# A change to a kernel

A Trainium2 kernel in raw Bass. Each change is traced through the code before it is run; then its result is given, and at the end why.

## The inputs

From the reference program:

~~~python
kernel_name = 'mk_gnn_preln_d4_gnn_r8_776d1c'
~~~

The reference program's inputs, by name, type and shape:

~~~text
x: float32 [12500, 128]
src: int32 [200000]
dst: int32 [200000]
edge_attr_128: float32 [200000, 128]
edge_attr_3: float32 [200000, 3]
edge_type_8: int32 [200000]
edge_weight: float32 [200000]
L0_gnn_bases: float32 [4, 128, 128]
L0_gnn_w_comp: float32 [8, 4]
L1_gnn_W_up0: float32 [32, 32]
L1_gnn_W_up1: float32 [32, 32]
L1_gnn_mlp_w0: float32 [8, 64]
L1_gnn_mlp_b0: float32 [64]
L1_gnn_mlp_w1: float32 [64, 64]
L1_gnn_mlp_b1: float32 [64]
L1_gnn_mlp_w2: float32 [64, 128]
L1_gnn_mlp_b2: float32 [128]
L1_gnn_W_out0: float32 [64, 32]
L1_gnn_W_out1: float32 [64, 32]
L2_gnn_Wl: float32 [128, 128]
L2_gnn_bl: float32 [128]
L2_gnn_W0: float32 [128, 128]
L2_gnn_b0: float32 [128]
L2_gnn_W2: float32 [128, 128]
L2_gnn_b2: float32 [128]
L2_gnn_gamma: float32 [128]
L2_gnn_beta: float32 [128]
L3_gnn_W1: float32 [128, 128]
L3_gnn_b1: float32 [128]
L3_gnn_W2: float32 [128, 128]
L3_gnn_b2: float32 [128]
~~~

## The kernel

This version passes the check below. Parts that the changes do not touch are left out, as marked.

~~~python
import concourse.bass as bass
from concourse import mybir
from contextlib import ExitStack
P = 128
NODES = 12500
EDGES = 200000
FEAT = 128
RELS = 8
BASES = 4
MUL = 32
CENTERS = 8
GT = 8
IG = 4
IT = GT * IG
ITS = -(-EDGES // (P * IT))
GROUPS = ITS * IG
# ... lines 17 to 23 stand in the diff
EPS = 1e-5
# ... lines 25 to 31 stand in the diff
           ident=128, mb0=1, mb1=1, cb0=1, ncen=1, rowm=3, rowno=1, eps=1)
EARLY = dict(bases=BASES * 128, wcomp=RELS * BASES, w0=128, w0t=128, b2a=128, b2b=128, kvec=KV, iota=128, before=128)
def offsets(table):
    at, out = 0, {}
    for name, n in table.items():
        out[name] = (at, at + n)
        at += n
# ... lines 39 to 45 stand in the diff
    i32 = mybir.dt.int32
    ALU = mybir.AluOpType
# ... lines 48 to 50 left out
    ds = bass.ds
# ... lines 52 to 60 left out
    accs = [nc.dram_tensor(f"acc{c}", [NP, FEAT], fp32).ap() for c in range(COPIES)]
    ctx = ExitStack()
    with ctx:
        def sb(name, shape, dt=fp32):
            return ctx.enter_context(nc.sbuf_tensor(name, shape, dt))
        def sem(name):
            return ctx.enter_context(nc.semaphore(name))
        X = sb("X", [P, NB, FEAT])
        A0 = sb("A0", [P, NP])
        A1 = sb("A1", [P, NP])
        WORK = sb("WORK", [P, 9568])
        R = sb("R", [P, RES_N])
# ... lines 73 to 78 left out
        DEG = sb("DEG", [P, 2, NB])
# ... lines 80 to 84 left out
        BANK = [ctx.enter_context(nc.psum_tensor(f"BANK{b}", [P, 512], fp32)) for b in range(8)]
        def res(name, rows=P):
            a, b = RES_AT[name]
            return R[0:rows, a:b]
        def work(at, n, rows=P):
            return WORK[0:rows, at:at + n]
        def early_w(name, rows=P):
# ... lines 92 to 117 left out
        pick = A0[:, 4352:6400].rearrange("p (s n) -> p s n", s=2)
        same = A0[:, 6400:8448].rearrange("p (s t e) -> p s t e", s=2, t=GT)
        hs2 = A0[:, 8448:9472].rearrange("p (s n) -> p s n", s=2)
# ... lines 121 to 139 stand in the diff
        kcmp = work(9100, KV)
        b2f = work(9264, 128)
        A1b = A1[:, :].bitcast(bf16)
# ... lines 143 to 178 left out
        oh_ready, hist_mm, deg_ok, deg_zero = (sem(n) for n in ("oh_ready", "hist_mm", "deg_ok", "deg_zero"))
# ... lines 180 to 198 left out
        part_in = [sem(f"part_in{s}") for s in range(2)]
# ... lines 200 to 202 left out
        staged, projected, added, stats = (sem(n) for n in ("staged", "projected", "added", "stats"))
        s_var, s_sd, s_norm = sem("s_var"), sem("s_sd"), sem("s_norm")
        hrow_ok, turned, ht_ok, made, row_ok = (sem(n) for n in ("hrow_ok", "turned", "ht_ok", "made", "row_ok"))
        made0, row0_a, row0_v = sem("made0"), sem("row0_a"), sem("row0_v")
        normed, affine, keep_ok = sem("normed"), sem("affine"), sem("keep_ok")
        fin = sem("fin")
# ... lines 209 to 215 stand in the diff
        credits += [(s, 4) for s in aggs.values()] + [(s, 2) for s in acc_done.values()] + [(s, 8) for s in msg_ok]
        block = ctx.enter_context(nc.Block())
        def rounds(eng):
            eng.wait_ge(s_nr, 1)
# ... lines 220 to 238 stand in the diff
        ROWS = (1, 2, 3, 4, 5)
        @block.sync
        def _(sp):
            sp.dma_start(dst_i, dst).then_inc(s_dst, 16)
            sp.dma_start(work(EARLY_FROM, EARLY_N), early).then_inc(s_early, 16)
# ... lines 244 to 256 left out
            with sp.Fori(0, NB // 2) as i:
                for s in range(2):
                    sp.wait_ge(row0_a, 2 * i + s + 3)
                    sp.wait_ge(row0_v, 2 * i + s + 3)
                    sp.dma_start(tab0_v[ds(2 * i + s, 1)].rearrange("b p f -> (b p) f"), t0row[:, s])\
                      .then_inc(row_out[s], 16)
# ... lines 263 to 273 stand in the diff
                else:
# ... lines 275 to 278 left out
            def index_pass(p):
                with sp.Fori(0, nr) as r:
                    with sp.Fori(0, ITS) as i:
# ... lines 282 to 295 left out
                        if p == 0:
                            sp.wait_ge(y_ok, n + 1)
                            sp.dma_start(y_d[ds(i, 1)].rearrange("a p t -> (a p) t"), vbuf.rearrange("p t c -> p (t c)"))\
                              .then_inc(y_out, 16)
# ... lines 300 to 306 stand in the diff
            sp.wait_ge(s_sidx, 1)
# ... lines 308 to 314 stand in the diff
            apart(sp)
# ... lines 316 to 329 left out
            for acc in accs:
                sp.dma_start(acc.rearrange("(p b) f -> p (b f)", p=P), A0[:, :]).then_inc(zero_out, 16)
# ... lines 332 to 338 stand in the diff
                apart(sp)
                with sp.Fori(0, ITS) as i:
                    n = r * ITS + i
                    for j in range(IG):
# ... lines 343 to 353 left out
                        sp.dma_start(drow[0:W, k], drow_d[ds(4 * i + j, 1), :].to_broadcast([W, GT * P])).then_inc(rbf_in[k], 16)
# ... lines 355 to 358 left out
                                         .rearrange("a p t -> (a p) t")).then_inc(idx_in[h], 16)
# ... lines 360 to 379 stand in the diff
            pool.partition_all_reduce(base, gmin, P, MAX).then_inc(s_gall, 1)
# ... lines 381 to 386 left out
            def scatter_pass():
                def turn2(n, is_first):
                    for j in range(IG):
                        if j % 2 == 0:
                            pool.wait_ge(idx_in[j // 2], 16 * (2 * ITS * nr + n + 1))
                        for t in range(GT):
# ... lines 393 to 402 left out
                            pool.indirect_dma_start(accs[c], bass.IndirectOffsetOnAxis(IDX[:, j // 2, col:col + 1], 0),
                                                    ring[:, j, t, :], None, compute_op=ALU.add).then_inc(scat[c], 16)
                with pool.Fori(0, nr) as r:
# ... lines 406 to 408 left out
                    for c in range(COPIES):
# ... lines 410 to 416 stand in the diff
                    scatter_pass()
                    pool.wait_ge(projected, 2 + units_before(4, SUMS))
                    pool.memset(A0[:, :], 0.0).then_inc(s_zero0[3], 1)
# ... lines 420 to 445 left out
        def _(act):
            act.dma_start(R[:, :], resident).then_inc(s_res, 16)
            act.wait_ge(s_res, 16)
            def root(which):
                act.wait_ge(s_var, which + 1)
                nc.scalar.activation(rstd, var, ACT.Sqrt, bias=res("eps")).then_inc(s_sd, 1)
            def degree_roots(k):
                act.wait_ge(s_deg, k + 1)
# ... lines 454 to 480 stand in the diff
                with act.Fori(0, ITS) as i:
# ... lines 482 to 488 left out
                    nc.scalar.activation(ebuf, ebuf, ACT.Exp, scale=-0.5).then_inc(exp_ok, 1)
            act.wait_ge(acc_done[0], 2 + GROUPS * nr)
            stage_sums(1)
            degree_roots(0)
# ... lines 493 to 505 stand in the diff
                    for j in range(IG):
# ... lines 507 to 509 left out
                        nc.scalar.activation(h1, BANK[0][:, :], ACT.Silu, bias=res("mb0")).then_inc(h1_ok, 1)
# ... lines 511 to 525 left out
            def copy_sums(n, j, m, s):
# ... lines 527 to 529 left out
                nc.scalar.activation(ring[:, j, 4 * s:4 * s + 4, :].rearrange("p t f -> p (t f)"), BANK[6 + s][:, :],
# ... lines 531 to 537 stand in the diff
                        if q + 1 < 2 * IG or not is_last:
# ... lines 539 to 543 left out
                n0 = r * ITS
                silu2(8 * n0, 0)
                with act.Fori(0, ITS - 1) as i:
                    turn2(n0 + i, False)
# ... lines 548 to 569 stand in the diff
                    degree_roots(1)
                stage_sums(p + 1)
        @block.vector
        def _(v):
            done = [0]
            def step(ins):
                done[0] += 1
                ins.then_inc(chain, 1)
                v.wait_ge(chain, done[0])
# ... lines 579 to 625 left out
            for k, name in enumerate(("b2a", "b2b")):
# ... lines 627 to 633 left out
                step(v.tensor_copy(B2S[:, k, :], b2f))
            step(v.tensor_scalar(res("ew"), res("ew"), float(CENTERS) ** 0.5, None, ALU.mult))
            v.tensor_scalar(res("woa")[32:64, :], res("woa")[32:64, :], 3.0 ** -0.5, None, ALU.mult).then_inc(s_ew, 1)
# ... lines 637 to 643 stand in the diff
                step(v.tensor_tensor(dif, dif, dif, ALU.mult))
                step(v.tensor_scalar(dif, dif, 0.25, None, ALU.mult))
                v.scalar_tensor_tensor(out=var, in0=var, scalar=1.0 / FEAT, in1=dif, op0=ALU.mult, op1=ALU.add)\
                 .then_inc(s_var, 1)
                v.wait_ge(s_sd, which + 1)
                step(v.reciprocal(rstd, rstd))
# ... lines 650 to 656 stand in the diff
            def x_block(c):
                return X[:, ds(c, 1), :].rearrange("p b f -> p (b f)")
            def split_bits(ints, part, bits):
                step(v.tensor_scalar(part, ints, P - 1, None, ALU.bitwise_and))
                step(v.tensor_copy(bits[:, 0], part))
                step(v.tensor_scalar(part, ints, 7, None, ALU.logical_shift_right))
                step(v.tensor_copy(bits[:, 1], part))
            split_bits(srcs_i, part_i, src_bits)
# ... lines 665 to 687 stand in the diff
                v.wait_ge(vec_in, 16 * (n + 1))
                v.tensor_tensor(vsq, vbuf, vbuf, ALU.mult).then_inc(y_step, 1)
                v.wait_ge(y_step, 4 * n + 1)
                v.tensor_reduce(vlen, vsq, AX.X, ALU.add).then_inc(y_step, 1)
# ... lines 692 to 710 left out
            def select(p, i, j, g):
# ... lines 712 to 715 left out
                at = sel[:, j % 2]
# ... lines 717 to 732 left out
            def move_windows(p, r):
                v.wait_ge(sel_ready[p], GROUPS * (r + 1))
                v.tensor_scalar(DREL[:, :], DREL[:, :], float(W), None, ALU.subtract).then_inc(moved[p], 1)
                v.tensor_scalar(ADDR[:, :], ADDR[:, :], float(W), float(ADDR_MAX), ALU.add, ALU.min).then_inc(moved[p], 1)
            def reset_windows(p):
                v.wait_ge(moved[p], 2 * nr + 1)
                step(v.tensor_scalar(DREL[:, :], DREL[:, :], NRW[:, 0:1], None, ALU.add))
# ... lines 740 to 745 stand in the diff
                    apart(v)
                    if p in COUNTED:
                        before = COUNTED.index(p) * nr
                        v.wait_ge(deg_ok, GROUPS * (before + r) + 1)
# ... lines 750 to 753 left out
                    with v.Fori(0, ITS) as i:
                        n = r * ITS + i
                        for j in range(IG):
# ... lines 757 to 761 left out
                            if p in COUNTED:
# ... lines 763 to 765 left out
                                for k, (at, wide) in enumerate(((0, P), (P, NB))):
                                    last = v.tensor_tensor(oh[:, :, at:at + wide],
# ... lines 768 to 771 left out
                            if p == 0:
                                v.wait_ge(srow0_in[j % 2], 16 * (2 * n + j // 2 + 1))
                                for t in range(GT):
                                    tile = GT * (4 * i + j) + t
                                    last = v.scalar_tensor_tensor(
# ... lines 777 to 781 left out
                            if p in COUNTED:
                                v.wait_ge(hist_mm, c + 2)
                                v.wait_ge(deg_ok, c + 1)
                                v.tensor_tensor(deg, deg, BANK[6][:, 0:NB], ALU.add).then_inc(deg_ok, 1)
                            if j:
                                accumulate(p, i, j - 1, g - 1)
                        accumulate(p, i, IG - 1, 4 * n + IG - 1)
# ... lines 789 to 806 stand in the diff
                v.wait_ge(deg_ok, (k + 1) * (GROUPS * nr) + 1)
                v.tensor_scalar(DEG[:, k], DEG[:, k], 1.0, None, ALU.max).then_inc(s_deg, 1)
            def invert_roots(k):
                v.wait_ge(s_degr, k + 1)
                step(v.reciprocal(DEG[:, k], DEG[:, k]))
# ... lines 812 to 818 left out
            invert_roots(0)
            finish_stats(1)
            A1r = A1[:, :].rearrange("p (b f) -> p b f", f=FEAT)
# ... lines 822 to 833 stand in the diff
            def messages1(i, j, s, m):
                h, t0 = j // 2, GT * (j % 2) + 4 * s
                w4 = BANK[2 + s][:, :].rearrange("p (t k m) -> p t k m", t=4, k=4)
                rows = ring[:, j, 4 * s:4 * s + 4, :]
# ... lines 838 to 852 left out
                v.tensor_tensor(ubuf, ubuf, m2[:, :, 2], ALU.add).then_inc(s_u, 1)
                v.wait_ge(s_scal, m + 1)
                v.tensor_tensor(m1, scal.unsqueeze(2).to_broadcast([P, 4, 3, 32]), y, ALU.mult)
                v.wait_ge(s_u, 2 * m + 2)
# ... lines 857 to 863 stand in the diff
            with v.Fori(0, nr) as r:
# ... lines 865 to 883 left out
            reset_windows(1)
# ... lines 885 to 890 stand in the diff
            def pick_rows(n, j):
# ... lines 892 to 895 left out
            def same_source(n, j):
# ... lines 897 to 900 left out
                for t in range(GT):
                    c = GT * j + t
                    last = v.tensor_scalar(same[:, j % 2, t, :], srow[:, j % 2, P * t:P * t + P], srcc[:, c:c + 1], None,
                                           ALU.is_equal)
                last.then_inc(same_ok, 1)
            with v.Fori(0, nr) as r:
# ... lines 907 to 923 left out
                n0 = r * ITS
# ... lines 925 to 930 left out
                v.tensor_scalar(NODE[:, :], NODE[:, :], float(W), None, ALU.add).then_inc(moved[2], 1)
# ... lines 932 to 997 stand in the diff
            ident = res("ident")
            pe.wait_ge(s_early, 16)
            mm(BANK[7][:, 0:128], early_w("w0"), early_w("w0t"), start=True, stop=True).then_inc(s_cmm, 1)
            nr = rounds(pe)
            pe.wait_ge(s_res, 16)
# ... lines 1003 to 1020 stand in the diff
            def plain_pass(p):
                with pe.Fori(0, nr) as r:
                    with pe.Fori(0, ITS) as i:
                        n = r * ITS + i
                        for j in range(IG):
                            g = 4 * n + j
                            if p in COUNTED:
                                c = COUNTED.index(p) * GROUPS * nr + g
                                pe.wait_ge(oh_ready, c + 1)
                                pe.wait_ge(deg_ok, c + 1)
                                for t in range(GT):
                                    last = mm(BANK[6][:, 0:NB], oh[:, t, 0:P], oh[:, t, P:P + NB],
                                              start=(t == 0), stop=(t == GT - 1))
                                last.then_inc(hist_mm, 1)
                            pe.wait_ge(sel_ready[p], g + 1)
                            pe.wait_ge(acc_done[p], g + 1)
                            pe.wait_ge(rows_in[p][j], 16 * GT * (n + 1))
                            for t in range(GT):
                                last = mm(BANK[4 + j % 2][:, 0:W], ring[:, j, t, :], sel[:, j % 2, t, :],
# ... lines 1040 to 1073 stand in the diff
            project(1)
            table(1, res("wup"))
# ... lines 1076 to 1087 left out
            def weights1(g, s):
# ... lines 1089 to 1092 left out
                for t in range(4):
                    to = BANK[2 + s][:, 128 * t:128 * t + 128]
                    mm(to, h2[:, 128 * t:128 * t + 128], res("w2p")[:, 128 * s:128 * s + 128], start=True, stop=False)
                    last = bias_mm(to, 0)
                last.then_inc(w_mm, 1)
            def sums1(j, g, s):
# ... lines 1099 to 1103 left out
                for a in range(2):
                    for t in range(4):
                        last = mm(BANK[4 + 2 * a + j % 2][:, 0:W], msg1[:, s, t, 128 * a:128 * a + 128],
# ... lines 1107 to 1212 left out
    res = np.zeros((P, RES_N), np.float32)
    early = np.zeros((P, EARLY_N), np.float32)
    def put(name, value, rows=slice(None)):
        lo, hi = RES_AT[name]
# ... lines 1217 to 1222 left out
    woa, wob = np.zeros((P, 128), np.float32), np.zeros((P, 128), np.float32)
# ... lines 1224 to 1257 left out
        lo, hi = EARLY_AT[name]
# ... lines 1259 to 1284 left out
~~~

## The check

Each version is built for the chip and then run in the instruction-level simulator with its race detector on. The run must end, and the outputs must be finite and agree with the reference within bounds. A version can fail by a data race, a semaphore race, a deadlock, NaN or inf, wrong values, a read of memory that it has not written, or a refusal by the build. The simulator fills memory that was never written with NaN and refuses most reads of bytes that still belong to an earlier tile. The race detector takes semaphore waits and drains, with what follows from them, as order. Queue order serves between TensorE's matmuls and transposes, except in the row-tile case below; on another engine it does not order a compute instruction's write after an earlier compute instruction's read, whatever the distance. It also counts as data races, when nothing orders them, two engines on one PSUM bank and 32-partition quadrant, reads included; two matmuls from different row tiles of one tiling mode into one bank and quadrant; and two Pool instructions in which different Q7 cores both read or both write the same 16 partitions, the cores being counted from each operand's start partition. A wait on an engine's compute instruction covers its earlier compute instructions. Most reads of SBUF or PSUM bytes last written under another tensor's name are refused, padding included.

## Change 1, to the kernel above

~~~diff
--- before.py
+++ after.py
@@ -17,7 +17,9 @@
 TILES = GROUPS * GT
 W = 80
 UNITS = 25
-NB = 4 * UNITS
+UB = 4
+UN = UB * P
+NB = UB * UNITS
 NP = NB * P
 KV = -(-NP // W)
 ADDR_MAX = NP - W
@@ -25,7 +27,6 @@
 COPIES = 4
 SPARE = NP - P
 LIN = GROUPS // 2
-LASTU = 2 * UNITS
 X_PARTS = ((0, 24), (24, 52), (52, 76), (76, NB))
 RES = dict(wup=128, woa=128, wob=128, ew=IG * 128, w1b=128, w2p=256, w2t=128, wlt=128,
            bl=128, gamma=128, beta=128, g1=128, g2=128, gb1=128, gb2=128,
@@ -39,7 +40,7 @@
     return out, at
 RES_AT, RES_N = offsets(RES)
 EARLY_AT, EARLY_N = offsets(EARLY)
-EARLY_FROM = 5120
+EARLY_FROM = 3072
 def gnn_kernel(nc, x, src, dst, srcl, dstl, etype, eweight, radii, evec, rbf, resident, early, out):
     fp32 = mybir.dt.float32
     bf16 = mybir.dt.bfloat16
@@ -121,19 +122,19 @@
         mout = A0[:, 9472:10496].rearrange("p (s n) -> p s n", s=2)
         msg2 = A0[:, 10496:11520].rearrange("p (s t f) -> p s t f", s=2, t=4)
         srcc = A0[:, 11520:11552].bitcast(i32)
-        parts = A0[:, 0:2048].rearrange("p (s c n) -> p s c n", s=2, c=COPIES)
-        stage = work(0, 1024).rearrange("p (s a n) -> p s a n", s=2, a=2)
-        hrow = work(1024, 512).rearrange("p (s b f) -> p s b f", s=2, b=2)
-        hT = work(1536, 512).rearrange("p (s b f) -> p s b f", s=2, b=2)
-        trow = work(2048, 512).rearrange("p (s b f) -> p s b f", s=2, b=2)
-        stat = work(2560, 6 * NB).rearrange("p (b c) -> p b c", c=6)
-        rstd = work(3160, NB)
-        nmr = work(3260, NB)
-        mean = work(3360, NB)
-        var = work(3460, NB)
-        dif = work(3560, NB)
-        t0row = work(6656, 2048).rearrange("p (s n) -> p s n", s=2)
-        wall = work(3712, RELS * 128)
+        parts = A0[:, 0:2 * COPIES * UN].rearrange("p (s c n) -> p s c n", s=2, c=COPIES)
+        stage = work(0, 4 * UN).rearrange("p (s a n) -> p s a n", s=2, a=2)
+        hrow = work(2048, 2 * UN).rearrange("p (s b f) -> p s b f", s=2, b=UB)
+        hT = work(3072, 2 * UN).rearrange("p (s b f) -> p s b f", s=2, b=UB)
+        trow = work(4096, 2 * UN).rearrange("p (s b f) -> p s b f", s=2, b=UB)
+        stat = work(5120, 6 * NB).rearrange("p (b c) -> p b c", c=6)
+        rstd = work(5720, NB)
+        nmr = work(5820, NB)
+        mean = work(5920, NB)
+        var = work(6020, NB)
+        dif = work(6120, NB)
+        t0row = work(7264, 2048).rearrange("p (s n) -> p s n", s=2)
+        wall = work(6220, RELS * 128)
         gmin = work(8704, GROUPS)
         base = work(8900, GROUPS)
         dmax = work(9096, 2)
@@ -209,7 +210,7 @@
         row_out = [sem(f"row_out{s}") for s in range(2)]
         carried = sem("carried")
         credits = [(staged, 2), (projected, 2), (added, 2), (hrow_ok, 2), (turned, 2), (ht_ok, 2), (made, 2),
-                   (row_ok, 2), (made0, 3), (row0_a, 2), (row0_v, 2), (hist_mm, 1), (deg_ok, 1),
+                   (row_ok, 2), (made0, UB + 1), (row0_a, 2), (row0_v, 2), (hist_mm, 1), (deg_ok, 1),
                    (h1_mm, 1), (h1_ok, 1), (h2_mm, 1), (h2_ok, 1), (w_mm, 1), (c_mm, 4), (c_ok, 2), (m_mm, 2),
                    (same0_ok, 2), (rows_mm, 4), (same_ok, 3), (m_cp, 2), (comb_mm, 4), (scat_ok, 2), (ring_free, IG - 1)]
         credits += [(s, 1) for s in moved + row_out + [y_out, emb_out, emb_ok]]
@@ -220,19 +221,27 @@
             return eng.value_load(NRI[0:1, 0:1], min_val=1, max_val=KV + 1)
         def apart(eng):
             eng.sem_inc(carried, 1)
-        def stored(k):
-            return 1 + (16 * (NB // 2 + UNITS * (k - 1)) if k else 0)
+        def stored(k, s):
+            tables = sum(UNITS // 2 + (s == (j + 1) % 2) for j in range(1, k))
+            return 1 + (16 * (NB // 2 + tables) if k else 0)
+        def slot(k, s):
+            return (s + k + 1) % 2
+        def turn_slot(k, s):
+            return (s + k) % 2
+        def each_unit(eng, body):
+            with eng.Fori(0, UNITS // 2) as i:
+                for s in range(2):
+                    body(2 * i + s, s)
+            body(UNITS - 1, 0)
         def one_ahead(eng, first, second):
             first(0, 0)
-            with eng.Fori(0, UNITS - 1) as i:
+            with eng.Fori(0, UNITS // 2) as i:
                 for s in range(2):
                     first(2 * i + s + 1, 1 - s)
                     second(2 * i + s, s)
-            first(LASTU - 1, 1)
-            second(LASTU - 2, 0)
-            second(LASTU - 1, 1)
+            second(UNITS - 1, 0)
         def units_before(k, stages):
-            return LASTU * sum(1 for j in stages if j < k)
+            return UNITS * sum(1 for j in stages if j < k)
         SUMS = (1, 2, 3, 4, 5)
         STAGED = (1, 2, 4, 5)
         HROWS = (0, 1, 2)
@@ -263,11 +272,11 @@
             nr = rounds(sp)
             def store_rows(k, table):
                 view = table.rearrange("(b p) f -> b p f", p=P)
-                with sp.Fori(0, UNITS) as i:
-                    for s in range(2):
-                        sp.wait_ge(row_ok, units_before(k, ROWS) + 2 * i + s + 3)
-                        sp.dma_start(view[ds(4 * i + 2 * s, 2)].rearrange("b p f -> p b f"), trow[:, s])\
-                          .then_inc(row_out[s], 16)
+                def store(u, s):
+                    s = slot(k, s)
+                    sp.wait_ge(row_ok, units_before(k, ROWS) + u + 3)
+                    sp.dma_start(view[ds(UB * u, UB)].rearrange("b p f -> p b f"), trow[:, s]).then_inc(row_out[s], 16)
+                each_unit(sp, store)
             def load_indices(p, h, i, n):
                 if p == 1:
                     sp.wait_ge(msg_ok[0], 8 * n + 4 * h + 4)
@@ -300,7 +309,7 @@
                             sp.wait_ge(emb_ok, n + 2)
                             sp.dma_start(emb_d[ds(i, 1)].rearrange("a q n -> (a q) n"), ebuf).then_inc(emb_out, 16)
             for s in range(2):
-                sp.wait_ge(row_out[s], stored(1))
+                sp.wait_ge(row_out[s], stored(1, s))
             sp.wait_ge(s_idx0, 16)
             sp.wait_ge(s_rows_out, 32)
             index_pass(0)
@@ -308,7 +317,7 @@
             sp.dma_start(sidx.rearrange("i p t -> p i t"), sidx_i.rearrange("p (i t) -> p i t", t=IT)).then_inc(s_sidx_out, 16)
             store_rows(1, tabs[1])
             for s in range(2):
-                sp.wait_ge(row_out[s], stored(2))
+                sp.wait_ge(row_out[s], stored(2, s))
             sp.wait_ge(y_out, 16 * ITS * nr + 1)
             apart(sp)
             sp.wait_ge(emb_out, 16 * ITS * nr + 1)
@@ -332,7 +341,7 @@
             store_rows(2, tabs[2])
             sp.wait_ge(zero_out, 16 * COPIES)
             for s in range(2):
-                sp.wait_ge(row_out[s], stored(3))
+                sp.wait_ge(row_out[s], stored(3, s))
             sp.dma_start(dsts_i, dst).then_inc(s_dsts, 16)
             with sp.Fori(0, nr) as r:
                 sp.wait_ge(moved[2], 2 * r + 1)
@@ -360,20 +369,21 @@
             for c in range(COPIES):
                 sp.wait_ge(scat[c], 16 * 2 * GROUPS * nr)
                 apart(sp)
-            with sp.Fori(0, UNITS) as i:
-                for s in range(2):
-                    sp.wait_ge(projected, units_before(3, SUMS) + 2 * i + s + 1)
-                    for c, acc in enumerate(accs):
-                        sp.dma_start(parts[:, s, c, :].rearrange("p (b f) -> p b f", b=2),
-                                     acc.rearrange("(b p) f -> b p f", p=P)[ds(4 * i + 2 * s, 2)]
-                                     .rearrange("b p f -> p b f")).then_inc(part_in[s], 16)
+            def load_parts(u, s):
+                s = slot(3, s)
+                sp.wait_ge(projected, units_before(3, SUMS) + u + 1)
+                for c, acc in enumerate(accs):
+                    sp.dma_start(parts[:, s, c, :].rearrange("p (b f) -> p b f", b=UB),
+                                 acc.rearrange("(b p) f -> b p f", p=P)[ds(UB * u, UB)]
+                                 .rearrange("b p f -> p b f")).then_inc(part_in[s], 16)
+            each_unit(sp, load_parts)
             store_rows(3, tabs[3])
             index_pass(3)
             store_rows(4, tabs[4])
             index_pass(4)
             store_rows(5, out)
             for s in range(2):
-                sp.wait_ge(row_out[s], stored(6))
+                sp.wait_ge(row_out[s], stored(6, s))
         @block.gpsimd
         def _(pool):
             pool.wait_ge(s_gmin, 1)
@@ -410,7 +420,7 @@
                         pool.wait_ge(scat[c], 16 * 2 * GROUPS * (r + 1))
             for p in range(5):
                 for s in range(2):
-                    pool.wait_ge(row_out[s], stored(p + 1))
+                    pool.wait_ge(row_out[s], stored(p + 1, s))
                 if p == 2:
                     pool.wait_ge(zero_out, 16 * COPIES)
                     pool.wait_ge(s_sidx_out, 16)
@@ -454,27 +464,26 @@
                 nc.scalar.activation(DEG[:, k], DEG[:, k], ACT.Sqrt).then_inc(s_degr, 1)
             def stage_sums(k):
                 halves = (A0, A1) if k == 2 else (A0,)
-                with act.Fori(0, UNITS) as i:
-                    for s in range(2):
-                        u = units_before(k, SUMS) + 2 * i + s
-                        act.wait_ge(projected, u + 1)
-                        for a, half in enumerate(halves):
-                            last = nc.scalar.activation(stage[:, s, a, :], half[:, ds(256 * (2 * i + s), 256)], ACT.Copy)
-                        last.then_inc(staged, 1)
+                def copy(u, s):
+                    act.wait_ge(projected, units_before(k, SUMS) + u + 1)
+                    for a, half in enumerate(halves):
+                        last = nc.scalar.activation(stage[:, slot(k, s), a, :], half[:, ds(UN * u, UN)], ACT.Copy)
+                    last.then_inc(staged, 1)
+                each_unit(act, copy)
             root(0)
             act.wait_ge(s_norm, 1)
             def h_rows(k, u, s):
                 act.wait_ge(turned, units_before(k, HROWS) + u + 1)
-                for b in range(2):
-                    at = ds(2 * u + b, 1)
-                    last = nc.scalar.activation(hrow[:, s, b, :], X[:, at, :].rearrange("p b f -> p (b f)"), ACT.Relu,
+                for b in range(UB):
+                    at = ds(UB * u + b, 1)
+                    last = nc.scalar.activation(hrow[:, turn_slot(k, s), b, :], X[:, at, :].rearrange("p b f -> p (b f)"), ACT.Relu,
                                                 bias=nmr[:, at], scale=rstd[:, at])
                 last.then_inc(hrow_ok, 1)
             def half_rows0(u, s):
-                for b in range(2):
-                    act.wait_ge(made0, 2 * u + b + 4)
-                    act.wait_ge(row_out[b], stored(0) + 16 * u)
-                    nc.scalar.activation(t0row[:, b, 0:512], BANK[4 + 2 * b][:, :], ACT.Copy).then_inc(row0_a, 1)
+                for b in range(UB):
+                    act.wait_ge(made0, UB * u + b + UB + 2)
+                    act.wait_ge(row_out[b % 2], stored(0, 0) + 16 * (UB // 2 * u + b // 2))
+                    nc.scalar.activation(t0row[:, b % 2, 0:512], BANK[4 + 2 * (b % 2)][:, :], ACT.Copy).then_inc(row0_a, 1)
             one_ahead(act, lambda u, s: h_rows(0, u, s), half_rows0)
             nr = rounds(act)
             with act.Fori(0, nr) as r:
@@ -493,13 +502,13 @@
             root(1)
             def transposed_rows(k, which):
                 act.wait_ge(s_norm, which + 1)
-                with act.Fori(0, UNITS) as i:
-                    for s in range(2):
-                        h_rows(k, 2 * i + s, s)
-                        if k == 2:
-                            act.wait_ge(hrow_ok, units_before(k, HROWS) + 2 * i + s + 3)
-                            nc.scalar.activation(A1[:, ds(256 * (2 * i + s), 256)],
-                                                 hrow[:, s].rearrange("p b f -> p (b f)"), ACT.Copy).then_inc(keep_ok, 1)
+                def rows(u, s):
+                    h_rows(k, u, s)
+                    if k == 2:
+                        act.wait_ge(hrow_ok, units_before(k, HROWS) + u + 3)
+                        nc.scalar.activation(A1[:, ds(UN * u, UN)], hrow[:, turn_slot(k, s)].rearrange("p b f -> p (b f)"),
+                                             ACT.Copy).then_inc(keep_ok, 1)
+                each_unit(act, rows)
             transposed_rows(1, 1)
             with act.Fori(0, nr) as r:
                 with act.Fori(0, ITS) as i:
@@ -531,7 +540,7 @@
                                      ACT.Copy).then_inc(scat_ok, 1)
             act.wait_ge(zero_out, 16 * COPIES)
             for s in range(2):
-                act.wait_ge(row_out[s], stored(3))
+                act.wait_ge(row_out[s], stored(3, s))
             with act.Fori(0, nr) as r:
                 def turn2(n, is_last):
                     for q in range(2 * IG):
@@ -548,22 +557,22 @@
                 turn2(n0 + ITS - 1, True)
             root(3)
             act.wait_ge(s_norm, 4)
-            with act.Fori(0, UNITS) as i:
-                for s in range(2):
-                    for b in range(2):
-                        c = 2 * (2 * i + s) + b
-                        h = A1[:, ds(128 * c, 128)]
-                        last = nc.scalar.activation(h, h, ACT.Identity, bias=nmr[:, ds(c, 1)], scale=rstd[:, ds(c, 1)])
-                    last.then_inc(normed, 1)
+            def own_norm(u, s):
+                for b in range(UB):
+                    c = UB * u + b
+                    h = A1[:, ds(P * c, P)]
+                    last = nc.scalar.activation(h, h, ACT.Identity, bias=nmr[:, ds(c, 1)], scale=rstd[:, ds(c, 1)])
+                last.then_inc(normed, 1)
+            each_unit(act, own_norm)
             root(4)
             act.wait_ge(s_norm, 5)
-            with act.Fori(0, UNITS) as i:
-                for s in range(2):
-                    for b in range(2):
-                        c = 2 * (2 * i + s) + b
-                        last = nc.scalar.activation(A1[:, ds(128 * c, 128)], X[:, ds(c, 1), :].rearrange("p b f -> p (b f)"),
-                                                    ACT.Relu, bias=nmr[:, ds(c, 1)], scale=rstd[:, ds(c, 1)])
-                    last.then_inc(normed, 1)
+            def h_of_layer3(u, s):
+                for b in range(UB):
+                    c = UB * u + b
+                    last = nc.scalar.activation(A1[:, ds(P * c, P)], X[:, ds(c, 1), :].rearrange("p b f -> p (b f)"),
+                                                ACT.Relu, bias=nmr[:, ds(c, 1)], scale=rstd[:, ds(c, 1)])
+                last.then_inc(normed, 1)
+            each_unit(act, h_of_layer3)
             for p in (3, 4):
                 act.wait_ge(acc_done[p], 2 + GROUPS * nr)
                 if p == 3:
@@ -637,7 +646,7 @@
             v.wait_ge(s_cmm, 1)
             v.tensor_copy(CW[:, :], BANK[7][:, 0:128]).then_inc(s_cok, 1)
             def finish_stats(which):
-                v.wait_ge(stats, LASTU * (which + 1))
+                v.wait_ge(stats, UNITS * (which + 1))
                 step(v.tensor_tensor(mean, stat[:, :, 1], stat[:, :, 4], ALU.add))
                 step(v.tensor_tensor(dif, stat[:, :, 1], stat[:, :, 4], ALU.subtract))
                 step(v.tensor_tensor(var, stat[:, :, 2], stat[:, :, 5], ALU.add))
@@ -650,7 +659,7 @@
                 v.scalar_tensor_tensor(out=nmr, in0=mean, scalar=-0.5, in1=rstd, op0=ALU.mult, op1=ALU.mult)\
                  .then_inc(s_norm, 1)
             def row_stats(rows_of, b0):
-                for b in range(2):
+                for b in range(UB):
                     at = ds(b0 + b, 1)
                     last = v.bn_stats(stat[:, at, :].rearrange("p b c -> p (b c)"), rows_of(b))
                 last.then_inc(stats, 1)
@@ -665,23 +674,22 @@
             step(v.tensor_copy(beforeb, early_w("before")))
             for c, (lo, hi) in enumerate(X_PARTS):
                 v.wait_ge(s_x[c], 16)
-                with v.Fori(lo // 4, hi // 4) as i:
-                    for s in range(2):
-                        c = 2 * (2 * i + s)
-                        row_stats(lambda b: x_block(c + b), c)
+                with v.Fori(lo // UB, hi // UB) as u:
+                    row_stats(lambda b: x_block(UB * u + b), UB * u)
             finish_stats(0)
             def turned_rows(k, u, s):
                 v.wait_ge(turned, units_before(k, HROWS) + u + 3)
                 if k == 0:
-                    v.wait_ge(made0, 2 * u + 1)
+                    v.wait_ge(made0, UB * u + 1)
                 else:
                     v.wait_ge(made, units_before(k, (1, 2)) + u + 1)
-                v.tensor_copy(hT[:, s].rearrange("p b f -> p (b f)"), BANK[2 + s][:, 0:256]).then_inc(ht_ok, 1)
+                s = turn_slot(k, s)
+                v.tensor_copy(hT[:, s].rearrange("p b f -> p (b f)"), BANK[2 + s][:, :]).then_inc(ht_ok, 1)
             def half_rows0(u, s):
-                for b in range(2):
-                    v.wait_ge(made0, 2 * u + b + 4)
-                    v.wait_ge(row_out[b], stored(0) + 16 * u)
-                    v.tensor_copy(t0row[:, b, 512:1024], BANK[5 + 2 * b][:, :]).then_inc(row0_v, 1)
+                for b in range(UB):
+                    v.wait_ge(made0, UB * u + b + UB + 2)
+                    v.wait_ge(row_out[b % 2], stored(0, 0) + 16 * (UB // 2 * u + b // 2))
+                    v.tensor_copy(t0row[:, b % 2, 512:1024], BANK[5 + 2 * (b % 2)][:, :]).then_inc(row0_v, 1)
             one_ahead(v, lambda u, s: turned_rows(0, u, s), half_rows0)
             v.wait_ge(s_ewt, 16)
             def begin_edges(i, n):
@@ -740,6 +748,8 @@
                 step(v.tensor_copy(ADDR[:, :], ADDR0[:, :]))
             def plain_pass(p):
                 deg = DEG[:, COUNTED.index(p)] if p in COUNTED else None
+                for s in range(2):
+                    v.wait_ge(row_out[s], stored(p + 1, s))
                 v.wait_ge(s_zero0[p], 1)
                 with v.Fori(0, nr) as r:
                     v.wait_ge(moved[p], 2 * r + 1)
@@ -789,18 +799,17 @@
                     move_windows(p, r)
                 reset_windows(p)
             def sums(k, add):
-                with v.Fori(0, UNITS) as i:
-                    for s in range(2):
-                        u = 2 * i + s
-                        v.wait_ge(projected, units_before(k, SUMS) + u + 3)
-                        add(u, s)
+                def unit(u, s):
+                    v.wait_ge(projected, units_before(k, SUMS) + u + 3)
+                    add(u, slot(k, s))
+                each_unit(v, unit)
             def add_to(k, rows, scale):
                 def add(u, s):
-                    both = rows[:, ds(2 * u, 2), :]
-                    v.scalar_tensor_tensor(out=both, in0=BANK[s][:, 0:256].rearrange("p (b f) -> p b f", b=2), scalar=scale,
-                                           in1=both, op0=ALU.mult, op1=ALU.add).then_inc(added, 1)
+                    some = rows[:, ds(UB * u, UB), :]
+                    v.scalar_tensor_tensor(out=some, in0=BANK[s][:, :].rearrange("p (b f) -> p b f", b=UB), scalar=scale,
+                                           in1=some, op0=ALU.mult, op1=ALU.add).then_inc(added, 1)
                     v.wait_ge(added, units_before(k, SUMS) + u + 3)
-                    row_stats(lambda b: rows[:, ds(2 * u + b, 1), :].rearrange("p b f -> p (b f)"), 2 * u)
+                    row_stats(lambda b: rows[:, ds(UB * u + b, 1), :].rearrange("p b f -> p (b f)"), UB * u)
                 return add
             plain_pass(0)
             def clip_degrees(k):
@@ -822,12 +831,14 @@
             def table_rows(k):
                 def made_rows(u, s):
                     v.wait_ge(made, units_before(k, (1, 2)) + u + 3)
-                    v.wait_ge(row_out[s], stored(k) + 8 * (u - s))
-                    made_v = BANK[4 + s][:, 0:256].rearrange("p (b f) -> p b f", b=2)
+                    used = 8 * (u - s)
+                    s = slot(k, s)
+                    v.wait_ge(row_out[s], stored(k, s) + used)
+                    made_v = BANK[4 + s][:, :].rearrange("p (b f) -> p b f", b=UB)
                     if k == 1:
                         ins = v.tensor_scalar(trow[:, s], made_v, float(MUL) ** -0.5, None, ALU.mult)
                     else:
-                        ins = v.tensor_tensor(trow[:, s], made_v, res("bl").unsqueeze(1).to_broadcast([P, 2, FEAT]), ALU.add)
+                        ins = v.tensor_tensor(trow[:, s], made_v, res("bl").unsqueeze(1).to_broadcast([P, UB, FEAT]), ALU.add)
                     ins.then_inc(row_ok, 1)
                 one_ahead(v, lambda u, s: turned_rows(k, u, s), made_rows)
             table_rows(1)
@@ -857,7 +868,7 @@
                 v.tensor_tensor(M[:, :, 32:64], w4[:, :, 3], ubuf, ALU.mult)
                 v.tensor_tensor(m2, vv, w4[:, :, 2].unsqueeze(2).to_broadcast([P, 4, 3, 32]), ALU.mult).then_inc(msg_ok[0], 1)
             for s in range(2):
-                v.wait_ge(row_out[s], stored(2))
+                v.wait_ge(row_out[s], stored(2, s))
             v.memset(emb[64:128, :], 0.0).then_inc(emb_pad, 1)
             v.wait_ge(s_zero0[1], 1)
             v.wait_ge(s_zero1, 1)
@@ -885,6 +896,7 @@
             sums(2, add_to(2, X, 1.0 / (8.0 * 16.0)))
             finish_stats(2)
             table_rows(2)
+            step(v.tensor_tensor(X[:, :, :], X[:, :, :], res("beta").unsqueeze(1).to_broadcast([P, NB, FEAT]), ALU.add))
             v.wait_ge(s_dsts, 16)
             split_bits(dsts_i, dpart_i, dst_bits)
             v.wait_ge(zero_out, 16 * COPIES)
@@ -932,66 +944,62 @@
                 v.tensor_scalar(ADDR[:, :], ADDR[:, :], float(W), float(ADDR_MAX), ALU.add, ALU.min).then_inc(moved[2], 1)
             v.wait_ge(moved[2], 2 * nr + 1)
             step(v.tensor_copy(ADDR[:, :], ADDR0[:, :]))
-            v.wait_ge(keep_ok, LASTU)
+            v.wait_ge(keep_ok, UNITS)
             sums(3, add_to(3, A1r, 1.0))
             finish_stats(3)
-            with v.Fori(0, UNITS) as i:
-                for s in range(2):
-                    u = 2 * i + s
-                    tmp = hT[:, s]
-                    v.wait_ge(normed, u + 1)
-                    v.tensor_tensor(tmp, A1r[:, ds(2 * u, 2), :], res("gamma").unsqueeze(1).to_broadcast([P, 2, FEAT]),
-                                    ALU.mult).then_inc(affine, 1)
-                    v.wait_ge(affine, 3 * u + 1)
-                    v.tensor_tensor(tmp, tmp, res("beta").unsqueeze(1).to_broadcast([P, 2, FEAT]), ALU.add).then_inc(affine, 1)
-                    v.wait_ge(affine, 3 * u + 2)
-                    v.tensor_tensor(X[:, ds(2 * u, 2), :], X[:, ds(2 * u, 2), :], tmp, ALU.add).then_inc(affine, 1)
-                    v.wait_ge(affine, 3 * u + 3)
-                    row_stats(lambda b: x_block(2 * u + b), 2 * u)
+            def add_layer2(u, s):
+                tmp = hT[:, s]
+                some = X[:, ds(UB * u, UB), :]
+                v.wait_ge(normed, u + 1)
+                v.tensor_tensor(tmp, A1r[:, ds(UB * u, UB), :], res("gamma").unsqueeze(1).to_broadcast([P, UB, FEAT]),
+                                ALU.mult).then_inc(affine, 1)
+                v.wait_ge(affine, 2 * u + 1)
+                v.tensor_tensor(some, some, tmp, ALU.add).then_inc(affine, 1)
+                v.wait_ge(affine, 2 * u + 2)
+                row_stats(lambda b: x_block(UB * u + b), UB * u)
+            each_unit(v, add_layer2)
             finish_stats(4)
-            with v.Fori(0, UNITS) as i:
-                for s in range(2):
-                    u = 2 * i + s
-                    v.wait_ge(normed, LASTU + u + 1)
-                    v.wait_ge(row_out[s], stored(3) + 16 * i)
-                    v.tensor_tensor(trow[:, s], A1r[:, ds(2 * u, 2), :],
-                                    DEG[:, 0, ds(2 * u, 2)].unsqueeze(2).to_broadcast([P, 2, FEAT]), ALU.mult)\
-                     .then_inc(row_ok, 1)
+            def rows3(u, s):
+                used = 8 * (u - s)
+                s = slot(3, s)
+                v.wait_ge(normed, UNITS + u + 1)
+                v.wait_ge(row_out[s], stored(3, s) + used)
+                v.tensor_tensor(trow[:, s], A1r[:, ds(UB * u, UB), :],
+                                DEG[:, 0, ds(UB * u, UB)].unsqueeze(2).to_broadcast([P, UB, FEAT]), ALU.mult)\
+                 .then_inc(row_ok, 1)
+            each_unit(v, rows3)
             def conv_rows(k, bias):
-                def add(u, s):
-                    t, rows = hT[:, s], trow[:, s]
-                    n0 = 2 * u if k == 4 else 2 * LASTU + 3 * u
-                    v.tensor_tensor(t, BANK[s][:, 0:256].rearrange("p (b f) -> p b f", b=2),
-                                    DEG[:, 1, ds(2 * u, 2)].unsqueeze(2).to_broadcast([P, 2, FEAT]), ALU.mult)\
+                def rows(u, s):
+                    used = 8 * (u - s)
+                    s = slot(k, s)
+                    t = hT[:, s]
+                    v.wait_ge(projected, units_before(k, SUMS) + u + 3)
+                    v.tensor_tensor(t, BANK[s][:, :].rearrange("p (b f) -> p b f", b=UB),
+                                    DEG[:, 1, ds(UB * u, UB)].unsqueeze(2).to_broadcast([P, UB, FEAT]), ALU.mult)\
                      .then_inc(added, 1)
                     v.wait_ge(added, units_before(k, SUMS) + u + 3)
-                    v.tensor_tensor(t, t, res(bias).unsqueeze(1).to_broadcast([P, 2, FEAT]), ALU.add).then_inc(fin, 1)
-                    v.wait_ge(fin, n0 + 1)
-                    v.scalar_tensor_tensor(out=t, in0=t, scalar=0.0, in1=A1r[:, ds(2 * u, 2), :], op0=ALU.max, op1=ALU.add)\
-                     .then_inc(fin, 1)
-                    v.wait_ge(fin, n0 + 2)
-                    if k == 5:
-                        v.tensor_tensor(t, t, A1r[:, ds(2 * u, 2), :], ALU.add).then_inc(fin, 1)
-                        v.wait_ge(fin, n0 + 3)
-                    return t, rows
-                return add
-            for k, bias in ((4, "gb1"), (5, "gb2")):
-                plain_pass(k - 1)
-                if k == 4:
-                    clip_degrees(1)
-                    invert_roots(1)
-                rows_of = conv_rows(k, bias)
-                with v.Fori(0, UNITS) as i:
-                    for s in range(2):
-                        u = 2 * i + s
-                        v.wait_ge(projected, units_before(k, SUMS) + u + 3)
-                        t, rows = rows_of(u, s)
-                        v.wait_ge(row_out[s], stored(k) + 16 * i)
-                        if k == 4:
-                            v.tensor_tensor(rows, t, DEG[:, 0, ds(2 * u, 2)].unsqueeze(2).to_broadcast([P, 2, FEAT]),
-                                            ALU.mult).then_inc(row_ok, 1)
-                        else:
-                            v.tensor_tensor(rows, t, X[:, ds(2 * u, 2), :], ALU.add).then_inc(row_ok, 1)
+                    v.tensor_tensor(t, t, res(bias).unsqueeze(1).to_broadcast([P, UB, FEAT]), ALU.add).then_inc(fin, 1)
+                    if k == 4:
+                        v.wait_ge(fin, 2 * u + 1)
+                        v.scalar_tensor_tensor(out=t, in0=t, scalar=0.0, in1=A1r[:, ds(UB * u, UB), :], op0=ALU.max, op1=ALU.add)\
+                         .then_inc(fin, 1)
+                        v.wait_ge(fin, 2 * u + 2)
+                        v.wait_ge(row_out[s], stored(k, s) + used)
+                        v.tensor_tensor(trow[:, s], t, DEG[:, 0, ds(UB * u, UB)].unsqueeze(2).to_broadcast([P, UB, FEAT]),
+                                        ALU.mult).then_inc(row_ok, 1)
+                    else:
+                        v.wait_ge(fin, 2 * UNITS + u + 1)
+                        v.wait_ge(row_out[s], stored(k, s) + used)
+                        v.scalar_tensor_tensor(out=trow[:, s], in0=t, scalar=0.0, in1=X[:, ds(UB * u, UB), :],
+                                               op0=ALU.max, op1=ALU.add).then_inc(row_ok, 1)
+                return rows
+            plain_pass(3)
+            clip_degrees(1)
+            invert_roots(1)
+            each_unit(v, conv_rows(4, "gb1"))
+            step(v.scalar_tensor_tensor(out=X[:, :, :], in0=A1r, scalar=2.0, in1=X[:, :, :], op0=ALU.mult, op1=ALU.add))
+            plain_pass(4)
+            each_unit(v, conv_rows(5, "gb2"))
         @block.tensor
         def _(pe):
             mm = nc.tensor.matmul
@@ -1003,18 +1011,20 @@
             pe.wait_ge(s_cok, 1)
             def turn(k, u, s):
                 u = units_before(k, HROWS) + u
+                s = turn_slot(k, s)
                 pe.wait_ge(hrow_ok, u + 3)
                 pe.wait_ge(ht_ok, u + 1)
-                for b in range(2):
+                for b in range(UB):
                     last = nc.tensor.transpose(BANK[2 + s][:, 128 * b:128 * b + 128], hrow[:, s, b, :], ident)
                 last.then_inc(turned, 1)
             def relations(u, s):
                 pe.wait_ge(ht_ok, u + 3)
-                for b in range(2):
-                    pe.wait_ge(row0_a, 2 * u + b + 1)
-                    pe.wait_ge(row0_v, 2 * u + b + 1)
-                    mm(BANK[4 + 2 * b][:, :], hT[:, s, b, :], wall[:, 0:512], start=True, stop=True)
-                    mm(BANK[5 + 2 * b][:, :], hT[:, s, b, :], wall[:, 512:1024], start=True, stop=True).then_inc(made0, 1)
+                for b in range(UB):
+                    k = 4 + 2 * (b % 2)
+                    pe.wait_ge(row0_a, UB * u + b + 1)
+                    pe.wait_ge(row0_v, UB * u + b + 1)
+                    mm(BANK[k][:, :], hT[:, s, b, :], wall[:, 0:512], start=True, stop=True)
+                    mm(BANK[k + 1][:, :], hT[:, s, b, :], wall[:, 512:1024], start=True, stop=True).then_inc(made0, 1)
             one_ahead(pe, lambda u, s: turn(0, u, s), relations)
             pe.wait_ge(row0_a, NB + 2)
             pe.wait_ge(row0_v, NB + 2)
@@ -1040,34 +1050,36 @@
                                           start=(t == 0), stop=(t == GT - 1))
                             last.then_inc(aggs[p], 1)
             def project(k):
-                with pe.Fori(0, UNITS) as i:
-                    for s in range(2):
-                        u = units_before(k, SUMS) + 2 * i + s
-                        pe.wait_ge(added, u + 1)
-                        if k == 3:
-                            pe.wait_ge(part_in[s], 16 * COPIES * (i + 1))
-                            for c in range(COPIES):
-                                last = mm(BANK[s][:, 0:256], ident, parts[:, s, c, :], start=(c == 0), stop=(c == COPIES - 1))
-                            last.then_inc(projected, 1)
-                            continue
-                        pe.wait_ge(staged, units_before(k, STAGED) + 2 * i + s + 3)
-                        for b in range(2):
-                            to = BANK[s][:, 128 * b:128 * b + 128]
-                            half = stage[:, s, 0, 128 * b:128 * b + 128]
-                            if k == 1:
-                                last = nc.tensor.transpose(to, half, ident)
-                            elif k == 2:
-                                mm(to, half, res("woa"), start=True, stop=False)
-                                last = mm(to, stage[:, s, 1, 128 * b:128 * b + 128], res("wob"), start=False, stop=True)
-                            else:
-                                last = mm(to, half, res("g1" if k == 4 else "g2"), start=True, stop=True)
+                def unit(u, s):
+                    loaded = 8 * COPIES * (u - s + 2)
+                    s = slot(k, s)
+                    pe.wait_ge(added, units_before(k, SUMS) + u + 1)
+                    if k == 3:
+                        pe.wait_ge(part_in[s], loaded)
+                        for c in range(COPIES):
+                            last = mm(BANK[s][:, :], ident, parts[:, s, c, :], start=(c == 0), stop=(c == COPIES - 1))
                         last.then_inc(projected, 1)
+                        return
+                    pe.wait_ge(staged, units_before(k, STAGED) + u + 3)
+                    for b in range(UB):
+                        to = BANK[s][:, P * b:P * b + P]
+                        half = stage[:, s, 0, P * b:P * b + P]
+                        if k == 1:
+                            last = nc.tensor.transpose(to, half, ident)
+                        elif k == 2:
+                            mm(to, half, res("woa"), start=True, stop=False)
+                            last = mm(to, stage[:, s, 1, P * b:P * b + P], res("wob"), start=False, stop=True)
+                        else:
+                            last = mm(to, half, res("g1" if k == 4 else "g2"), start=True, stop=True)
+                    last.then_inc(projected, 1)
+                each_unit(pe, unit)
             def table(k, weights):
                 def product(u, s):
                     pe.wait_ge(ht_ok, units_before(k, HROWS) + u + 3)
                     pe.wait_ge(row_ok, units_before(k, ROWS) + u + 1)
-                    for b in range(2):
-                        last = mm(BANK[4 + s][:, 128 * b:128 * b + 128], hT[:, s, b, :], weights, start=True, stop=True)
+                    for b in range(UB):
+                        last = mm(BANK[4 + slot(k, s)][:, P * b:P * b + P], hT[:, turn_slot(k, s), b, :], weights,
+                                  start=True, stop=True)
                     last.then_inc(made, 1)
                 one_ahead(pe, lambda u, s: turn(k, u, s), product)
             plain_pass(0)
~~~

### Trace

1. The diff, in order.
- Constants: UB=4 and UN=512 arrive, LASTU goes, UNITS stays 25, NB=100. EARLY_FROM moves from 5120 to 3072.
- WORK: stage, hrow, hT and trow double, and stat, rstd..dif, wall and t0row move. parts takes A0[0:4096].
- made0 credit becomes UB+1.
- stored(k, s), slot, turn_slot, each_unit and one_ahead cover 25 units.
- sync: store_rows, load_parts. gpsimd: stored per slot.
- scalar: stage_sums, h_rows, half_rows0, keep copies, both norm passes.
- vector: row_stats, turned_rows, half_rows0, a new row_out wait in plain_pass, sums, table_rows, an X += beta, add_layer2, rows3, conv_rows, an X += 2*A1.
- tensor: turn, relations, project, table.

2. WORK columns.
- stage 0..2048, hrow ..3072, hT ..4096, trow ..5120, stat ..5720, rstd, nmr, mean, var, dif ..6220, wall 6220..7244, t0row 7264..9312. WORK has 9568. These are disjoint.
- EARLY_N = 512+32+4*128+160+2*128 = 1472, so early is 3072..4544: clear of wall, which is built from it, but under hT and trow.
- Who may still read early when hT is first written? Vector writes hT in turned_rows, after `step(v.tensor_copy(beforeb, early_w("before")))`, whose wait covers earlier vector reads, and after `v.wait_ge(s_cmm, 1)`, which covers the PE read of w0 and w0t. Any further reader is in omitted lines.

3. t0row now covers gmin (8704..8900), base (8900..9096), dmax, kcmp (9100..9260) and part of b2f (9264..9392). Are these dead? t0row is written only after made0, hence after PE's relations. PE passes `nr = rounds(pe)` before its first turn, so s_nr and the chain of gmin, base and dmax behind it are complete. Vector's reads lie before the steps ahead of finish_stats(0). Later readers of base would be in omitted lines; ADDR0, NRW and DREL are named as separate copies. Nothing printed conflicts.

4. Layer 0 counts.
- made0 starts at 5. Relations adds one per block. half_rows0 waits `UB * u + b + UB + 2`: block 0 needs 6, i.e. one done; block 99 needs 105, i.e. 100 done.
- turned_rows waits 4u+1: u=2 needs 9, four blocks done, which is unit 0, the last user of that hT slot.
- PE waits row0 >= 4u+b+1 with credit 2, so block n-2, the same bank pair, is copied.
- row_out: block 4u+b has 2u+b//2 earlier stores on slot b%2; the last block, 99, waits 1+16*49.
- Can the engines lock? Each runs first(u+1) after second(u-1). turned_rows(u+1) needs relations(u-1), which needs only copies from second(u-1) and before. The cycle is absent.

5. Odd unit counts make slots alternate across stages.
- SUMS and ROWS start at global unit 25(k-1), and slot gives (s+k+1)%2, the same parity. HROWS starts at 25k, and turn_slot gives (s+k)%2.
- stored: table 1 stores 13 on slot 0 and 12 on slot 1, so stored(2,0)=1+16*63 and stored(2,1)=1+16*62. Table 2 gives 13 to slot 1; the formula adds for s=(2+1)%2=1.
- `used = 8 * (u - s)`: u=0 or 1 gives 0, u=13 gives 96, u=24 gives 192=16*12. That equals earlier uses of the slot.
- part_in: `8 * COPIES * (u - s + 2)` gives 64, 64, 128 and 832 at u=24, which is 13 loads of four copies. A slot reloads only after unit u-2 is projected, so no second load's increments can meet the wait.

6. PSUM. Each unit now fills one 512-column fp32 bank, and no matmul output exceeds one bank, as the Trainium skill's PSUM page requires. In project(2) each 128-column group completes before the next start, so cleared bits do no harm. PE waits `added` at G+u+1 with credit 2, so vector has finished with that bank two units back. table uses `BANK[4 + slot(k, s)]` and made_rows reads the same after row_ok and made at matching counts; hT uses turn_slot on both sides. No bank meets two engines.

7. trow at 4096..5120 may lie under pass buffers. Vector could write these before the store DMA finishes reading. plain_pass now waits row_out at stored(p+1, s) for p=0, 3, 4; pass 1 waits stored(2, s); pass 2 waits s_dsts, issued by sync after stored(3, s). Pool and scalar wait likewise. sync enters index_pass(3) with no such wait, but the gather index buffer is IDX, not a WORK view; its declaration is omitted. This closes as far as printed.

8. `step(v.tensor_tensor(X[:, :, :], ...` adds beta after table_rows(2). Is scalar still reading X in h_rows(2)? The last turned_rows waits for all turned units, which follow all hrow_ok; the keep copy reads hrow. Later X is read only in add_layer2, which now omits beta. Two SBUF inputs, both starting at partition 0, are legal. Values agree.

9. `X = 2*A1 + X` after conv 4: scalar's last X reads precede normed, all awaited in rows3. Conv 5 formerly added A1 twice and then X; max(t,0)+X now equals it. fin: conv 4 gives 2u+1 and 2u+2, total 50; conv 5 waits 50+u+1. affine: 2u+1, 2u+2.

10. Does a vector hT write follow its earlier read? conv unit u's last op reads t; unit u+1 waits its own fin, which covers that op, before unit u+2 overwrites. add_layer2 waits affine 2u+2 after its reader. For scalar, the keep copy of unit u reads hrow; unit u+1's hrow_ok wait covers it before unit u+2 writes.

11. parts reaching A0[4096) instead of 2048 might overwrite layer-2 buffers. sync waits all scat counts first, and every scatter depends on the chain of reads, so they precede. pick begins at 4352. Pool's memset of A0 waits projected 2+75, all of layer 2's units.

12. Stats counts: 6+7+6+6=25 units from X_PARTS, and finish_stats waits 25*(which+1); keep_ok gives 25. No surviving printed use of LASTU.

13. No printed line leads to a fault. The riskiest new access is the moved trow and t0row under other buffers. It is closed by the new `v.wait_ge(row_out[s], stored(p + 1, s))` and by s_nr ahead of relations; the omitted WORK views are the remaining risk, chiefly as a data race. The forecast is a pass.

Verdict before the run: it passes the check (chance of passing: 77 in 100).

### Result

The version passed the check.

## Why change 1 passed

A near version failed with a data race:

~~~text
RaceCondition: Single-core race (core 0)
WRITE(WORK) without proper synchronization with prior op READ(WORK) that updates row_out0 to 1409, but this WRITE only waited on row_out0 >= 1393. The prior op is SDMA packets on HWDGE queue of SP (qSPDynamicHW) engines 0,1,2,3,4,5,6,7,8,9,10,11,12,13,14,15 (#2006 on engine 0).
Prior Instruction I-648 :  SP DMACopy wait:S[row_ok]>=77 out=[dt.float32@tab3_set+1572864:[[128, 128], [16384, 4], [1, 128]]] in=[dt.float32@WORK_set+4096:[[9568, 128], [128, 4], [1, 128]]] queue=qSPDynamicHW mode=Copy oob_is_err=True cce_op=AluOpType.bypass single_packet=False ant_dge_precooked=True  update:S[row_out0]+=16
[cut]
~~~

From that version to this one:

~~~diff
--- before.py
+++ after.py
@@ -749,4 +749,6 @@
             def plain_pass(p):
                 deg = DEG[:, COUNTED.index(p)] if p in COUNTED else None
+                for s in range(2):
+                    v.wait_ge(row_out[s], stored(p + 1, s))
                 v.wait_ge(s_zero0[p], 1)
                 with v.Fori(0, nr) as r:
~~~

The easiest break was the moved `trow = work(4096, 2 * UN)`. A DMA reads it for the row stores, and a later pass writes `WORK` again. The near version lacks only the two `row_out` lines at the head of `plain_pass`, and its message matches.

The named store writes tab3 at element 1572864 = 96*128*128, blocks 96 to 99, from `WORK` column 4096. It is unit 24 of `store_rows(3, tabs[3])`: row_ok 50+24+3 = 77, slot 0. It brings row_out0 to 1+16*(50+13+12+13) = 1409.

The write had waited for 1393, which is `rows3` at its last unit: `stored(3, s) + used` = 1201+192. That wait frees the slot for reuse and covers only the store before. The message does not name the writing instruction. It is likely a vector write in `plain_pass(3)`, whose `WORK` views are left out.

`v.wait_ge(row_out[s], stored(p + 1, s))` asks for `stored(4, 0)` = 1409, so the final store has finished reading. The rule is the checker's, as the message shows it here: a vector write needs a wait that covers a sync DMA's read of the same bytes.

The kernel before the change had no such vector wait in `plain_pass`. There `trow` was `work(2048, 512)`; Pool's `row_out` waits and scalar's at `stored(3)` stood already, but the pass views over it are not printed.

On a chip. No chip run of this version is shown, and a pass in the simulator leaves that open.

The trace in hindsight. The forecast was right. Step 7 decided it: it named `trow` under pass buffers and the new `row_out` wait, which the near run confirms for slot 0 of pass 3.

Step 7 is false in "Pool and scalar wait likewise": Pool waits `stored(p + 1, s)` for all five passes, but the only printed scalar `row_out` wait at a pass is `stored(3, s)`. Step 8 is false in "Later X is read only in add_layer2": `h_of_layer3`, the `X = 2*A1 + X` step and conv 5 read it too, all later. Step 6 is false in having `made_rows` read after `row_ok`: it waits `made` and `row_out` and itself raises `row_ok`, which `product` on the tensor engine waits for.

Steps 2, 3, 7 and 11 leaned on left-out `WORK` and `A0` readers; the pass settles those doubts for the simulator. The other counts hold.

To carry over. When a DMA-read buffer moves onto space that a later pass reuses, check that the first new writer waits for the final store's semaphore value, since the loop's own slot wait stops one store short.
